# A change to a kernel

A Trainium2 kernel in raw Bass. Each change is traced through the code before it is run; then its result is given, and at the end why.

## The inputs

The reference program's inputs, by name, type and shape:

~~~text
x: float32 [2, 512, 512]
ctx_512: float32 [2, 1024, 128]
g_xattn: float32 [1]
g_ffn: float32 [1]
L0_xattn_Wq: float32 [2048, 512]
L0_xattn_w_kc_q: float32 [16, 128, 384]
L0_xattn_w_kc_kv: float32 [16, 128, 128]
L0_xattn_W_qr: float32 [16, 384, 64]
L0_xattn_W_kr: float32 [16, 128, 64]
L0_xattn_Wo: float32 [512, 2048]
L0_ffn_w1: float32 [2048, 512]
L0_ffn_g1: float32 [512]
L0_ffn_w2: float32 [2048, 512]
L0_ffn_g2: float32 [512]
L0_ffn_w3: float32 [512, 2048]
L0_ffn_g3: float32 [2048]
~~~

## The kernel

This version passes the check below. Parts that the changes do not touch are left out, as marked.

~~~python
from contextlib import ExitStack
import numpy as np
import concourse.bass as bass
from concourse import mybir
ALU = mybir.AluOpType
ACT = mybir.ActivationFunctionType
F32 = mybir.dt.float32
F32R = mybir.dt.float32r
BF16 = mybir.dt.bfloat16
FP8 = mybir.dt.float8e4
I32 = mybir.dt.int32
I16 = mybir.dt.int16
AX_X = mybir.AxisListType.X
P = 128
BATCH, SEQ, DIM = 2, 512, 512
LCTX, DC = 1024, 128
HEADS, HK, DCQ, R = 16, 128, 384, 64
FF = 2048
TOK = BATCH * SEQ
TT = TOK // P
ST = SEQ // P
LT = LCTX // P
DT = DIM // P
# ... lines 24 to 27 left out
WPARTS = 4
WHALF = FF // 2
# ... lines 30 to 34 left out
SCORE_STEP = {3: (1, 1), 7: (2, 0)}
# ... lines 36 to 47 left out
    {0: ("m",), 2: ("a",), 4: ("out", 3, 0), 5: ("out", 3, 1), 6: ("b", 0)},
    {0: ("b", 1), 2: ("q", 0), 4: ("out", 0, 0), 5: ("out", 0, 1)},
    {0: ("k", 0, 0), 1: ("k", 0, 1), 4: ("out", 1, 0), 5: ("out", 1, 1)},
    {0: ("k", 1, 0), 1: ("q", 1), 2: ("k", 1, 1), 4: ("out", 2, 0), 5: ("out", 2, 1)},
# ... lines 52 to 57 stand in the diff
        behind = task[0] in ("m", "a", "k", "q")
        return not (first and before or last and behind)
    early = last and w == 3
    return {c - early: task for c, task in SIDE[w].items() if wanted(task)}
PROLOGUE_TASKS = [("m",), ("a",), ("k", 0, 0), ("k", 0, 1), ("q", 0, 0), ("q", 0, 1), ("q", 1), ("k", 1, 0), ("k", 1, 1)]
CTX_BANK = 3
PRO_BANK = (0, 1, CTX_BANK, 0, 2, 0, CTX_BANK, 0, CTX_BANK)
PRO_INDEX = {t: i for i, t in enumerate(PROLOGUE_TASKS)}
WARM_PRODUCTS = 11
LN1_GROUPS = (slice(0, 2), slice(2, 4), slice(4, 8))
def orders(first, last):
    seq = [t for w in range(4) for _, t in sorted(side_tasks(w, first, last).items())]
    skip = 2 if first else 0
    return {t: i + skip for i, t in enumerate(seq)}
def task_before(variant, w, c):
    if c == 0 and w == 0:
        return None
    return side_tasks(w if c else w - 1, variant == "first", variant == "last").get((c - 1) % LT)
ORDER = {"first": orders(True, False), "mid": orders(False, False), "last": orders(False, True)}
# ... lines 77 to 86 stand in the diff
    return HI_PER_PAIR * p + (HI_BASE + HI_ORDER[variant][task])
BANKS = 3
PLACES = 51
def bank_users(first, last):
    users = []
    for w in range(4):
        side = side_tasks(w, first, last)
# ... lines 94 to 98 left out
USERS = {v: bank_users(v == "first", v == "last") for v in ("first", "mid", "last")}
PLACE0 = {"first": PLACES - 1 - len(USERS["first"]), "mid": 0, "last": 0}
PLACE = {v: {u: PLACE0[v] + i for i, u in enumerate(us)} for v, us in USERS.items()}
assert len(USERS["mid"]) <= PLACES and USERS["first"][-3:] == USERS["mid"][-3:]
def bank_of(variant, user):
    return PLACE[variant][user] % BANKS
def bank_before(variant, user):
    at = PLACE[variant][user] - BANKS
    if at < PLACE0[variant]:
        if variant == "first":
            return None, False
        at += PLACES
        mid = USERS["mid"]
        return (mid[at], True) if at < len(mid) else (None, False)
    return USERS[variant][at - PLACE0[variant]], False
def build(nc, A):
    with ExitStack() as ctx:
        def sb(name, shape, dt=F32):
            return ctx.enter_context(nc.sbuf_tensor(name, shape, dt))
        def pst(name, shape, dt=F32):
            return ctx.enter_context(nc.psum_tensor(name, shape, dt))
        def sem(name):
            return ctx.enter_context(nc.semaphore(name))
# ... lines 122 to 127 stand in the diff
        silu_warm = small[:, 24:25]
        w_mean = small[:, 48:51]
        w_eps = small[:, 51:54]
        W_INV = 54
# ... lines 132 to 144 left out
        f_scr = small[:, 190:208]
        ln2_rstd = small[:, 208:216]
        ln2_nbias = small[:, 216:224]
# ... lines 148 to 157 stand in the diff
        k_lo = sa("k_lo", [P, BATCH, LCTX], F32R)
        q_hi = sa("q_hi", [P, BATCH, SEQ], F32R)
        q_lo = sa("q_lo", [P, BATCH, SEQ], F32R)
        wq_s = sa("wq_s", [P, 2, DIM])
# ... lines 162 to 169 stand in the diff
        wkr_s = sa("wkr_s", [P, 2, R])
        kv_hi = sa("kv_hi", [P, BATCH, LT, DC], F32R)
        kv_lo = sa("kv_lo", [P, BATCH, LT, DC], F32R)
        et_hi = sa("et_hi", [P, ET_RING, NF], F32R)
        et_lo = sa("et_lo", [P, ET_RING, NF], F32R)
        ctx_hi = sa("ctx_hi", [P, 2, SEQ], F32R)
        ctx_lo = sa("ctx_lo", [P, 2, SEQ], F32R)
        b_hi = sa("b_hi", [P, 2, DIM], F32R)
        b_lo = sa("b_lo", [P, 2, DIM], F32R)
        wkv_s = sa("wkv_s", [P, 2, DC])
        wo_s = sa("wo_s", [P, 2, DIM])
# ... lines 181 to 184 left out
        q12T = sb("q12T", [P, 2, 2, DT, P], BF16)
# ... lines 186 to 189 left out
        h_f = sb("h_f", [P, 2, FF])
        hg = sb("hg", [P, 2, FF])
        junk_h = sb("junk_h", [P, FF])
        qn3 = sb("qn3", [P, 2, FF], I16)
        q3T = sb("q3T", [P, 2, FF // P, P], BF16)
# ... lines 195 to 213 left out
        XT_BANK = (ps_s4[:, 0, :], ps_s4[:, 1, :], ps_b[:, 1, :], ps_b[:, 2, :], ps_ctx[:, :], ps_b[:, 1, :], ps_b[:, 2, :], ps_b[:, 0, :])
        KVT_BANK = (ps_s4[:, 2, :], ps_s4[:, 3, :], ps_b[:, 1, :], ps_b[:, 2, :])
        xn = E[:, 1, :, :].rearrange("p a b -> p (a b)").rearrange("p (t d) -> p t d", d=DIM)
# ... lines 217 to 222 stand in the diff
        ld_const, ld_gate = sem("ld_const"), sem("ld_gate")
        ld_qw, ld_kr, ld_bw, ld_g, ld_g3 = (sem(n) for n in ("ld_qw", "ld_kr", "ld_bw", "ld_g", "ld_g3"))
        ld_w = [sem("ld_w0"), sem("ld_w1")]
        dve_pro, pow_done, xnt_psum, xnt_copied = (sem(n) for n in ("dve_pro", "pow_done", "xnt_psum", "xnt_copied"))
        xn_dve, xn_pool = sem("xn_dve"), sem("xn_pool")
        kv0_front, kv0_back, kv1_ready = (sem(n) for n in ("kv0_front", "kv0_back", "kv1_ready"))
# ... lines 229 to 234 stand in the diff
        scores_done, max_done, exp_done, inv_done, scaled = (
            sem(n) for n in ("scores_done", "max_done", "exp_done", "inv_done", "scaled"))
        et_done, ethi_done, et_split, pv_done, ctxhi_done, ctx_done = (
            sem(n) for n in ("et_done", "ethi_done", "et_split", "pv_done", "ctxhi_done", "ctx_done"))
        pool_passed, pe_passed, dve_passed, act_passed = (sem(n) for n in ("pool_passed", "pe_passed", "dve_passed", "act_passed"))
        w_taken, w_total, mean_chain, w_tanh_ready = (
            sem(n) for n in ("w_taken", "w_total", "mean_chain", "w_tanh_ready"))
        x_dram = A["x"].rearrange("(t p) d -> p t d", p=P)
        out_dram = A["out"].rearrange("(t p) d -> p t d", p=P)
        ctx_dram = A["ctx"].rearrange("(b p l) d -> p b l d", p=P, b=BATCH)
        trig_dram = A["trig"].rearrange("c (p l) d -> p c l d", p=P)
        block = ctx.enter_context(nc.Block())
        LAST_SIDE = SIDE_PER_PAIR * 7 + SIDE_BASE + len(ORDER["last"])
        def rope_parts(eng, b, ls):
            half = DC // 2
            def pairs(x, lo, hi):
                return x[:, b, ls, lo:hi].rearrange("p l (i two) -> p l i two", two=2)
            def table(c, lo, hi):
                n = (hi - lo) // 2
                return trig[:, c, ls, lo // 2:hi // 2].rearrange("p l (i o) -> p l i o", o=1)\
                    .broadcast_to([P, ls.stop - ls.start, n, 2])
            return (lambda: eng.tensor_tensor(pairs(rot, 0, half), pairs(kv_raw, half, DC), table(1, 0, half), ALU.mult),
                    lambda: eng.tensor_tensor(pairs(rot, half, DC), pairs(kv_raw, 0, half), table(1, half, DC), ALU.mult),
                    lambda: eng.tensor_tensor(pairs(kv_raw, 0, DC), pairs(kv_raw, 0, DC), table(0, 0, DC), ALU.mult),
                    lambda: eng.tensor_tensor(kv_raw[:, b, ls, :], kv_raw[:, b, ls, :], rot[:, b, ls, :], ALU.add))
        FRONT, BACK, WHOLE = slice(0, LT // 2), slice(LT // 2, LT), slice(0, LT)
        def is0(p):
            return isinstance(p, int) and p == 0
# ... lines 263 to 266 left out
        y_ready, yg_ready, yam_ready, yms_ready, yrms_ready, yfac_chain, q12_ready, ydeq_ready = (
            sem(n) for n in ("y_ready", "yg_ready", "yam_ready", "yms_ready", "yrms_ready",
                             "yfac_chain", "q12_ready", "ydeq_ready"))
        t12_done, q12T_ready, gate_done, up_done, sil_done, h_done, hg_done, ham_ready = (
            sem(n) for n in ("t12_done", "q12T_ready", "gate_done", "up_done", "sil_done", "h_done", "hg_done",
                             "ham_ready"))
        hms_ready, hms_scaled, hrms_ready, hfac_chain, q3_ready, t3_done, et_free = (
            sem(n) for n in ("hms_ready", "hms_scaled", "hrms_ready", "hfac_chain", "q3_ready",
                             "t3_done", "et_free"))
        hdeq_ready, q3_half, hsq_done = sem("hdeq_ready"), sem("q3_half"), sem("hsq_done")
        mm3_done, side_read, stored, ffn_chain, atanh_dve, atanh_act, ln2_var, ln2_done, ln2_bias = (
            sem(n) for n in ("mm3_done", "side_read", "stored", "ffn_chain", "atanh_dve", "atanh_act", "ln2_var",
# ... lines 279 to 310 left out
        def ffn_sp(sp):
# ... lines 312 to 316 left out
            with sp.Fori(0, TT) as t:
                sp.wait_ge(side_read, t + (SIDE_READ0 + 1))
                sp.dma_start(out_dram[:, bass.ds(t, 1), :], x_sb[:, bass.ds(t, 1), :]).then_inc(stored, 16)
# ... lines 320 to 340 left out
        def hidden_root(pool, t, k):
# ... lines 342 to 344 left out
            nc.gpsimd.tensor_scalar(ms, ms, 1.0 / FF, RMS_EPS, ALU.mult, ALU.add).then_inc(hms_scaled, 1)
# ... lines 346 to 400 left out
        def ffn_pe_early(pe, w, c):
            if (w, c) in TURN_AT:
                if TURN_AT[w, c][0] < 0:
                    pe.wait_ge(exp_done, ST * UNITS)
# ... lines 405 to 472 left out
        def norm_act(act, t, k):
# ... lines 474 to 476 left out
            nc.scalar.activation(y_f[:, k, :], x_tile(t + 2), ACT.Identity, bias=small[:, bass.ds(t + 218, 1)],
                                 scale=small[:, bass.ds(t + 210, 1)]).then_inc(y_ready, 1)
# ... lines 479 to 484 left out
        def turned_rows(act, t, k):
            act.wait_ge(t12_done, t + 2)
            copy_act(q12T[:, 1 - k, :, :, :].rearrange("p i c s -> p (i c s)"), t12_bank(t).bitcast(I16)).then_inc(q12T_ready, 1)
        def hidden_square(act, t, k):
# ... lines 489 to 491 left out
            nc.scalar.activation(junk_h[:, :], h_f[:, k, :], ACT.Square, accum_out=h_ms[:, k:k + 1]).then_inc(hms_ready, 1)
# ... lines 493 to 503 left out
        def ffn_act(act):
            t3 = ps_et.rearrange("p a b -> p (a b)").bitcast(I16).rearrange("p (a c) -> p a c", a=2)
            def step(t, k, mm=False, norm=False, turn=False, quant=False, out=False):
                if norm and t > 2:
                    norm_act(act, t, k)
                for c in range(HC):
# ... lines 510 to 515 left out
                    if out and c in T3_AT:
                        a = T3_AT.index(c)
                        act.wait_ge(t3_done, 2 * t + (a - 3))
                        copy_act(q3T[:, k, 8 * a:8 * a + 8, :].rearrange("p c s -> p (c s)"), t3[:, a, :]).then_inc(et_free, 1)
# ... lines 520 to 536 left out
            def square_part(c):
# ... lines 538 to 540 left out
                nc.scalar.activation(junk_h[:, c * NF:(c + 1) * NF], h_f[:, LAST % 2, c * NF:(c + 1) * NF], ACT.Square,
                                     accum_out=h_sq4[:, c:c + 1]).then_inc(hsq_done, 1)
# ... lines 543 to 548 left out
            def copy_half(t, a):
                act.wait_ge(t3_done, 2 * t + (a + 1))
                copy_act(q3T[:, t % 2, 8 * a:8 * a + 8, :].rearrange("p c s -> p (c s)"), t3[:, a, :]).then_inc(et_free, 1)
# ... lines 552 to 565 left out
        def ln2_stats(dve, i):
            tiles = range(TT)[LN2_GROUPS[i]]
            if i < 3:
                dve.wait_ge(side_freed, side_index(7, "last", ("out", i, 1)) + 1)
# ... lines 570 to 651 left out
        def dve_last_outs(dve):
            for s in range(2):
                dve.wait_ge(side_done, LAST_SIDE + s + 1)
                x = x_sb[:, 6 + s, :]
                nc.vector.scalar_tensor_tensor(x, ps_b[:, s % 3, :], g_tanh[:, 0:1], x, ALU.mult, ALU.add)\
                    .then_inc(side_freed if s == 0 else side_read, 1)
# ... lines 658 to 691 left out
        def ffn_dve(dve):
# ... lines 693 to 709 left out
            def step(t, k, mm=False, norm=False, turn=False, quant=False, out=False):
# ... lines 711 to 760 left out
                if out and not (isinstance(t, int) and t == LAST):
# ... lines 762 to 778 left out
        def halves_before(p, mode):
            return SUM_HALVES * p if mode == "sum" else QUANT_HALVES * p + (SUM_HALVES - QUANT_HALVES) * SUM_PAIRS
        def load_q(sp, p):
            sp.dma_start(wkcq_s[:, :, :, :], A["wkcqT"][bass.ds(p, 1)].rearrange("o q h t k -> q (o h) t k")).then_inc(ld_qw, 16)
            sp.dma_start(wqr_s[:, :, :, :], A["wqr"][bass.ds(p, 1)].rearrange("o q h t r -> q (o h) t r")).then_inc(ld_qw, 16)
        def load_wq(sp, p):
            sp.dma_start(wq_s[:, :, :], A["wq"][bass.ds(p, 1)].rearrange("o h k d -> k (o h) d")).then_inc(ld_wq, 16)
        def load_kr(sp, p):
            sp.dma_start(wkr_s[:, :, :], A["wkr"][bass.ds(p, 1)].rearrange("o h d r -> d (o h) r")).then_inc(ld_kr, 16)
# ... lines 788 to 793 stand in the diff
            if variant != "last":
                sp.wait_ge(side_done, 2 if is0(p) else SIDE_PER_PAIR * p + (SIDE_BASE - SIDE_PER_PAIR + ORDER["mid"][("a",)] + 1))
                load_q(sp, p + 1)
# ... lines 797 to 799 left out
            if not is0(p):
                sp.wait_ge(side_done, SIDE_PER_PAIR * p + (SIDE_BASE - SIDE_PER_PAIR + ORDER["mid"][("b", 1)] + 1))
                load_bw(sp, p)
            if mode is None:
                return
            if is0(p):
# ... lines 806 to 828 stand in the diff
            for p in range(4, 7):
                sp_pair(sp, p, "mid", "quant")
            sp_pair(sp, 7, "last", None)
            ffn_sp(sp)
        def pool_scale(pool, p, w, t):
            e = E[:, w % 2, t, :]
            k = (w % 2) * ST + t
            pool.wait_ge(inv_done, 16 * p + (4 * w + t + 1))
            pool.sem_inc(pool_passed, 1)
            nc.gpsimd.tensor_scalar(e, e, rowinv[:, k:k + 1], 1.0, ALU.mult, ALU.mult).then_inc(scaled, 1)
        def pool_unit(pool, p, w, last=False):
            for t in range(ST):
                pool_scale(pool, p, w, t)
                if last:
                    ffn_pool_early(pool, t)
        def pool_pair(pool, p, last=False):
            for w in range(4 - last):
                if last and w == 2:
                    ln2_root(pool, 0)
                pool_unit(pool, *next_unit(p, w), last=last and w == 2)
        @block.gpsimd
        def _(pool):
            pool.dma_start(g_raw[:, 0:1], A["g_x"].partition_broadcast(P)).then_inc(ld_gate, 16)
            pool.dma_start(g_raw[:, 1:2], A["g_f"].partition_broadcast(P)).then_inc(ld_gate, 16)
            def root(i):
                cols = LN1_GROUPS[i]
                pool.wait_ge(ln_var, i + 1)
                nc.gpsimd.tensor_tensor(ln_rstd[:, cols], ln_eps[:, cols], minus_half[:, cols], ALU.pow).then_inc(pow_done, 1)
            def normed_row(t):
# ... lines 858 to 864 stand in the diff
            turn_a()
            turn_b().then_inc(rope_pool, 1)
            pool.wait_ge(rope_pool, 1)
# ... lines 868 to 880 stand in the diff
            normed_row(6)
            normed_row(7)
            pool.wait_ge(rope_pool, 4)
            add().then_inc(kv1_ready, 1)
            for t in range(ST):
                pool_scale(pool, 0, 0, t)
            pool_pair(pool, 0)
            with pool.Fori(1, 7) as p:
                pool_pair(pool, p)
            pool_pair(pool, 7, last=True)
            ffn_pool(pool)
        def out_matmuls(into, u, s):
            for h in range(2):
                cols = slice((2 * s + h) * P, (2 * s + h + 1) * P)
                nc.tensor.matmul(into, ctx_hi[:, u % 2, cols], b_hi[:, h, :], start=(h == 0), stop=False)
                nc.tensor.matmul(into, ctx_lo[:, u % 2, cols], b_hi[:, h, :], start=False, stop=False)
                last = nc.tensor.matmul(into, ctx_hi[:, u % 2, cols], b_lo[:, h, :], start=False, stop=(h == 1))
            return last
        def query_rows(task):
            return slice(0, SEQ) if len(task) == 2 else slice(task[2] * SEQ // 2, (task[2] + 1) * SEQ // 2)
        def prologue_bank(i):
            return ps_ctx[:, :] if PRO_BANK[i] == CTX_BANK else ps_b[:, PRO_BANK[i], :]
        def side_matmuls(pe, p, variant, task, into, at=None):
            kind = task[0]
            q = p if at is not None else p + 1
            if kind == "m":
                pe.wait_ge(ld_qw, 32 * q + 32)
                if at is not None:
                    pe.wait_ge(mz_zeroed, 1)
                for h in range(2):
                    for t in range(QT):
                        rhs = wqr_s[:, h, t, :].rearrange("p (o r) -> p o r", o=1).broadcast_to([P, 2, R])
                        last = nc.tensor.matmul(into[:, h * P:(h + 1) * P].rearrange("p (o r) -> p o r", o=2),
                                                wkcq_s[:, h, t, :], rhs, start=(t == 0), stop=(t == QT - 1))
            elif kind == "a":
                pe.wait_ge(side_freed, 1 if at is not None else side_index(p, variant, ("m",)) + 1)
                pe.wait_ge(ld_wq, 16 * q + 16)
                for c in range(DT):
                    for h in range(2):
                        last = nc.tensor.matmul(into[:, c * P:(c + 1) * P], wq_s[:, h, c * P:(c + 1) * P],
                                                mz[:, h, :], start=(h == 0), stop=(h == 1))
            elif kind == "k":
                _, b, j = task
                pe.wait_ge(wk_ready, 1 if at is not None else p + 2)
                if at is not None:
                    pe.wait_ge(kvt_ready, 2 * b + j + 1)
                cols = slice(j * NF, (j + 1) * NF)
                wh = wk_hi[:, :, :].rearrange("p a r -> p (a r)")
                wl = wk_lo[:, :, :].rearrange("p a r -> p (a r)")
                nc.tensor.matmul(into, wh, kvT_hi[:, b, cols], start=True, stop=False)
                nc.tensor.matmul(into, wl, kvT_hi[:, b, cols], start=False, stop=False)
                last = nc.tensor.matmul(into, wh, kvT_lo[:, b, cols], start=False, stop=True)
            elif kind == "q":
                b, rows = task[1], query_rows(task)
# ... lines 935 to 945 stand in the diff
                last = nc.tensor.matmul(into, wkv_s[:, h, :], wo_s[:, h, :], start=True, stop=True)
            else:
                _, u, s = task
                if u == 0 and s == 0:
                    pe.wait_ge(side_freed, side_index(p, variant, ("b", 1)) + 1)
                pe.wait_ge(ctx_done, 4 * p if u == 3 else 4 * p + u + 1)
                last = out_matmuls(into, u, s)
            last.then_inc(side_done, 1)
        def score_matmuls(pe, p, w, s):
            if not (is0(p) and w == 0 and s == 0):
                pe.wait_ge(exp_done, 16 * p + (4 * w + 2 * s))
            b, half = divmod(w, 2)
            rows = slice((2 * half + s) * P, (2 * half + s + 1) * P)
            for j in range(2):
                cols = slice(j * NF, (j + 1) * NF)
                for i, (q, k) in enumerate(((q_hi, k_hi), (q_hi, k_lo), (q_lo, k_hi))):
                    for h in range(HEADS_AT_ONCE):
                        head = slice(h * R, (h + 1) * R)
                        last = nc.tensor.matmul(ps_s[:, h, cols], q[head, b, rows], k[head, b, cols],
# ... lines 965 to 967 left out
        def pv_matmuls(pe, p, w, c):
            pe.wait_ge(et_split, 32 * p + (8 * w + c + 1))
            if c == 0 and not (is0(p) and w == 0):
# ... lines 971 to 976 left out
        def wait_bank(pe, p, variant, user):
            before, earlier = bank_before(variant, user)
            if before is None:
                if variant == "first" and bank_of(variant, user) == 0:
                    pe.wait_ge(side_freed, PRO_INDEX["k", 1, 0] + 1)
            elif before[0] == "turn":
                pe.wait_ge(et_split, 32 * p + (8 * before[1] + before[2] + 1 - (32 if earlier else 0)))
            elif earlier:
                pe.wait_ge(side_freed, side_index(p, "mid", before) + (1 - SIDE_PER_PAIR))
            else:
                pe.wait_ge(side_freed, side_index(p, variant, before) + 1)
        mean_psum = ps_b[:, (PLACES - 1) % BANKS, 0:24]
        def mean_matmul(pe):
# ... lines 990 to 992 left out
            pe.wait_ge(side_freed, side_index(3, "mid", before) + 1)
            nc.tensor.matmul(mean_psum, minus_half[:, 0:1].broadcast_to([P, P]), w_sum, start=True, stop=True).then_inc(w_total, 1)
        def pe_pair(pe, p, variant, mean=False):
            for w in range(4):
                tasks = side_tasks(w, variant == "first", variant == "last")
                for c in range(LT):
                    if c == 0:
                        pe.wait_ge(scaled, 16 * p + (4 * w + 4))
                    if is0(p) and w == 0 and c == 1:
                        pe.wait_ge(side_freed, len(PROLOGUE_TASKS))
# ... lines 1003 to 1005 left out
                    into = ps_b[:, bank_of(variant, ("turn", w, c)), :]
# ... lines 1007 to 1010 left out
                    ahead, half = SCORE_STEP.get(c, (4, 0))
                    if w + ahead < (4 if variant == "last" else 6) and ahead < 4:
                        if (w + ahead, half) == (2, 0) and not is0(p):
                            pe.wait_ge(side_freed, side_index(p, "mid", max(BATCH1, key=ORDER["mid"].get)) + (1 - SIDE_PER_PAIR))
                        elif (w + ahead, half) == (4, 0):
                            pe.wait_ge(side_freed, side_index(p, variant, max(BATCH0, key=ORDER[variant].get)) + 1)
# ... lines 1017 to 1025 left out
        def pe_last_out(pe, s):
            if s == 0:
                pe.wait_ge(et_split, LT * UNITS)
                pe.wait_ge(ctx_done, UNITS)
                pe.wait_ge(side_freed, LAST_SIDE)
            out_matmuls(ps_b[:, s % 3, :], 3, s).then_inc(side_done, 1)
        @block.tensor
        def _(pe):
            def task(i):
                side_matmuls(pe, 0, "first", PROLOGUE_TASKS[i], prologue_bank(i), at=i)
            def turn_kv(g, into):
                b, half = divmod(g, 2)
                pe.wait_ge(kv1_ready if b else (kv0_front, kv0_back)[half], 1)
                for l in range(4):
                    last = nc.tensor.transpose(into[:, l * P:(l + 1) * P], kv_raw[:, b, 4 * half + l, :], ident[:, :])
                last.then_inc(kvt_psum, 1)
            def turn_x(t, into):
                ready, count = {0: (xn_dve, 1), 1: (xn_dve, 2), 2: (xn_pool, 1), 3: (xn_pool, 2),
                                4: (xn_dve, 3), 5: (xn_dve, 4), 6: (xn_pool, 3), 7: (xn_pool, 4)}[t]
                pe.wait_ge(ready, count)
                for c in range(DT):
                    last = nc.tensor.transpose(into[:, c * P:(c + 1) * P], xn[:, t, c * P:(c + 1) * P], ident[:, :])
                last.then_inc(xnt_psum, 1)
            pe.wait_ge(mz_zeroed, 1)
            for _ in range(WARM_PRODUCTS):
# ... lines 1051 to 1061 stand in the diff
            turn_x(2, XT_BANK[2])
            pe.wait_ge(side_freed, 5)
            score_matmuls(pe, 0, 0, 0)
            turn_x(3, XT_BANK[3])
            task(5)
            turn_x(4, XT_BANK[4])
            score_matmuls(pe, 0, 0, 1)
            pe.wait_ge(xnt_copied, 4)
            turn_x(5, XT_BANK[5])
            turn_x(6, XT_BANK[6])
            pe.wait_ge(side_freed, 6)
            turn_x(7, XT_BANK[7])
            pe.wait_ge(xnt_copied, 6)
            turn_kv(2, KVT_BANK[2])
            pe.wait_ge(xnt_copied, 7)
# ... lines 1077 to 1080 left out
            pe.wait_ge(side_freed, 7)
            task(8)
            pe_pair(pe, 0, "first")
            with pe.Fori(1, 4) as p:
                pe_pair(pe, p, "mid")
            mean_matmul(pe)
            for p in range(4, 7):
                pe_pair(pe, p, "mid", mean=True)
# ... lines 1089 to 1092 left out
        def copy_act(out, in_):
            return nc.scalar.activation(out, in_, ACT.Copy)
        def side_high(act, p, variant, task, bank_in, at=None):
            idx = side_index(p, variant, task) if at is None else at
            act.wait_ge(side_done, idx + 1)
            kind = task[0]
            if kind == "k":
                _, b, j = task
                cols = slice(j * NF, (j + 1) * NF)
                last = copy_act(k_hi[:, b, cols], bank_in)
# ... lines 1103 to 1111 stand in the diff
                act.wait_ge(kv0_back, 1)
            else:
                act.wait_ge(kv1_ready, 1)
            copy_act(kv_hi[:, b, :, :], kv_raw[:, b, :, :]).then_inc(kvhi_ready, 1)
        def wk_high(act, ready):
            act.wait_ge(ld_kr, ready)
            copy_act(wk_hi[:, :, :], wkr_s[:, :, :]).then_inc(wkhi_ready, 1)
        def exp_tile(act, p, w, t):
            act.wait_ge(max_done, 16 * p + (4 * w + t + 1))
            k = (w % 2) * ST + t
            nc.scalar.activation(E[:, w % 2, t, :], ps_s[:, t % 2, :], ACT.Exp, bias=negmax[:, k:k + 1],
                                 accum_out=rowsum[:, k:k + 1]).then_inc(exp_done, 1)
        def ctx_high(act, p, w):
            act.wait_ge(pv_done, 32 * p + (8 * w + 8))
            copy_act(ctx_hi[:, w % 2, :], ps_ctx[:, :]).then_inc(ctxhi_done, 1)
        def sum_half(act, p, g):
            j, half = divmod(g, 2)
            if not (is0(p) and g == 0):
# ... lines 1130 to 1136 stand in the diff
            if g == 0:
                act.wait_ge(mean_chain, 4)
            act.wait_ge(ld_w[half], 8 * halves_before(p, "quant") + 16 * (j + 1))
            act.sem_inc(act_passed, 1)
            nc.scalar.activation(w_stage[:, half, :], w_stage[:, half, :], ACT.Tanh, scale=small[:, bass.ds(p + (W_INV - SUM_PAIRS), 1)])\
                .then_inc(w_tanh_ready, 1)
        def act_pair(act, p, variant, mode):
            g = 0
            for w in range(4):
                for c in range(LT):
                    if c == CTX_STEP and w:
                        ctx_high(act, p, w - 1)
                    elif c == CTX_STEP and variant != "first":
                        ctx_high(act, p - 1, 3)
                    task = task_before(variant, w, c)
                    if task and task[0] in HI_KINDS:
                        side_high(act, p, variant, task, ps_b[:, bank_of(variant, task), :])
                    act.wait_ge(et_done, 32 * p + (8 * w + c + 1))
                    copy_act(et_hi[:, c % ET_RING, :], ps_b[:, bank_of(variant, ("turn", w, c)), :]).then_inc(ethi_done, 1)
                    if c in EXP_STEP and not (variant == "last" and w == 3):
                        exp_tile(act, *next_unit(p, w), EXP_STEP[c])
                    if (w, c) == WK_AT and variant != "last":
# ... lines 1159 to 1164 stand in the diff
                    if c in TANH_STEPS[w] and mode == "quant":
                        tanh_half(act, p, g)
                        g += 1
                    if variant == "last":
# ... lines 1169 to 1176 stand in the diff
            def task(i):
                side_high(act, 0, "first", PROLOGUE_TASKS[i], prologue_bank(i), at=i)
            def kvt_high(g):
                b, half = divmod(g, 2)
                act.wait_ge(kvt_psum, g + 1)
# ... lines 1182 to 1193 stand in the diff
            xnt_copy(3)
            exp_tile(act, 0, 0, 0)
            exp_tile(act, 0, 0, 1)
# ... lines 1197 to 1201 left out
            kvt_high(2)
            kvt_high(3)
# ... lines 1204 to 1209 left out
            act_pair(act, 0, "first", "sum")
            with act.Fori(1, 4) as p:
                act_pair(act, p, "mid", "sum")
            for p in range(4, 7):
                act_pair(act, p, "mid", "quant")
            act_pair(act, 7, "last", None)
            silu(act, 0, 0, 3)
            ctx_high(act, 7, 3)
            ffn_act(act)
        def lo_part(out, full, hi):
# ... lines 1220 to 1234 stand in the diff
                last = lo_part(k_lo[:, b, cols], bank_in, k_hi[:, b, cols])
            elif kind == "q":
                rows = query_rows(task)
                last = lo_part(q_lo[:, task[1], rows], bank_in[:, 0:rows.stop - rows.start], q_hi[:, task[1], rows])
            elif kind == "b":
                last = lo_part(b_lo[:, task[1], :], bank_in, b_hi[:, task[1], :])
            else:
# ... lines 1242 to 1247 stand in the diff
        def wk_low(dve, ready):
            dve.wait_ge(wkhi_ready, ready)
            lo_part(wk_lo[:, :, :], wkr_s[:, :, :], wk_hi[:, :, :]).then_inc(wk_ready, 1)
        def max_tile(dve, p, w, t):
            dve.wait_ge(scores_done, 16 * p + (4 * w + t + 1))
            k = (w % 2) * ST + t
            nc.vector.tensor_reduce(negmax[:, k:k + 1], ps_s[:, t % 2, :], AX_X, ALU.max, negate=True).then_inc(max_done, 1)
        def inv_tile(dve, p, w, t):
            dve.wait_ge(exp_done, 16 * p + (4 * w + t + 1))
            k = (w % 2) * ST + t
            nc.vector.reciprocal(rowinv[:, k:k + 1], rowsum[:, k:k + 1]).then_inc(inv_done, 1)
        def ctx_low(dve, p, w):
            dve.wait_ge(ctxhi_done, 4 * p + (w + 1))
            lo_part(ctx_lo[:, w % 2, :], ps_ctx[:, :], ctx_hi[:, w % 2, :]).then_inc(ctx_done, 1)
        def round_half(dve, p, g):
            j, half = divmod(g, 2)
# ... lines 1264 to 1269 stand in the diff
        def dve_pair(dve, p, variant, mode):
            g = 0
            for w in range(4):
                scores = not (variant == "last" and w == 3)
                for c in range(LT):
# ... lines 1275 to 1277 left out
                    elif c == CTX_STEP and variant != "first":
# ... lines 1279 to 1285 left out
                    lo_part(et_lo[:, c % ET_RING, :], ps_b[:, bank_of(variant, ("turn", w, c)), :], et_hi[:, c % ET_RING, :])\
# ... lines 1287 to 1292 left out
                    if c in MAX_STEP and scores:
                        max_tile(dve, *next_unit(p, w), MAX_STEP[c])
                    if (w, c) == WK_AT and variant != "last":
# ... lines 1296 to 1301 stand in the diff
                    if variant == "last":
                        ffn_dve_early(dve, w, c)
        @block.vector
        def _(dve):
# ... lines 1306 to 1312 left out
            def stats(i):
                cols = LN1_GROUPS[i]
                for t in range(TT)[cols]:
                    if t % 2 == 0:
                        dve.wait_ge(ld_x[t // 2], 16)
                    last = nc.vector.bn_stats(ln_st[:, t, :], x_sb[:, t, :])
                link(last)
                for t in range(TT)[cols]:
                    last = nc.vector.bn_aggr(ln_mv[:, t, :], ln_st[:, t, :])
                link(last)
                nc.vector.tensor_scalar(ln_eps[:, cols], ln_mv[:, cols, 1], LN_EPS, None, ALU.add).then_inc(ln_var, 1)
            def negbias(i):
                cols = LN1_GROUPS[i]
                dve.wait_ge(pow_done, i + 1)
                nc.vector.scalar_tensor_tensor(ln_nbias[:, cols], ln_mv[:, cols, 0], -1.0, ln_rstd[:, cols], ALU.mult, ALU.mult)\
                    .then_inc(ln_bias, 1)
            def normed_row(t):
                nc.vector.tensor_scalar(xn[:, t, :], x_sb[:, t, :], ln_mv[:, t, 0:1], ln_rstd[:, t:t + 1],
                                        ALU.subtract, ALU.mult).then_inc(xn_dve, 1)
            def task(i):
                side_low(dve, 0, "first", PROLOGUE_TASKS[i], prologue_bank(i), at=i, hi_at=i - 2)
            def kvt_low(g):
                b, hf = divmod(g, 2)
# ... lines 1336 to 1345 stand in the diff
            turn_a()
            link(turn_b())
# ... lines 1348 to 1360 stand in the diff
            max_tile(dve, 0, 0, 0)
            max_tile(dve, 0, 0, 1)
            negbias(2)
            normed_row(4)
            inv_tile(dve, 0, 0, 0)
            normed_row(5)
# ... lines 1367 to 1379 left out
            dve_pair(dve, 0, "first", "sum")
            with dve.Fori(1, 4) as p:
                dve_pair(dve, p, "mid", "sum")
# ... lines 1383 to 1385 left out
            nc.vector.tensor_scalar(w_mean, w_mean, -2.0 / (DIM * FF), None, ALU.mult).then_inc(mean_chain, 1)
# ... lines 1387 to 1429 left out
~~~

## The check

Each version is built for the chip and then run in the instruction-level simulator with its race detector on. The run must end, and the outputs must be finite and agree with the reference within bounds. A version can fail by a data race, a semaphore race, a deadlock, NaN or inf, wrong values, a read of memory that it has not written, or a refusal by the build. The simulator fills memory that was never written with NaN and refuses most reads of bytes that still belong to an earlier tile.

## Change 1, to the kernel above

~~~diff
--- before.py
+++ after.py
@@ -52,6 +52,8 @@
 ]
 WK_AT = (1, 1)
 KV1_AT = (1, 6)
+XN_AT = ((0, 2), (0, 6), (1, 3), (1, 7))
+XN_LOAD_PAIR = 5
 def side_tasks(w, first, last):
     def wanted(task):
         before = task[:2] == ("out", 3)
@@ -77,10 +79,10 @@
 BATCH0, BATCH1 = ([("q", b), ("k", b, 0), ("k", b, 1)] for b in range(BATCH))
 SIDE_PER_PAIR = len(ORDER["mid"])
 SIDE_BASE = len(PROLOGUE_TASKS) - 2
-HI_KINDS = ("q", "k", "b")
+HI_KINDS = ("a", "q", "k", "b")
 HI_ORDER = {v: {t: i for i, t in enumerate([t for t in o if t[0] in HI_KINDS])} for v, o in ORDER.items()}
 HI_PER_PAIR = len(HI_ORDER["mid"])
-HI_BASE = sum(t[0] in HI_KINDS for t in PROLOGUE_TASKS)
+HI_BASE = sum(t[0] in HI_KINDS and t[0] != "a" for t in PROLOGUE_TASKS)
 def side_index(p, variant, task):
     return SIDE_PER_PAIR * p + (SIDE_BASE + ORDER[variant][task])
 def hi_index(p, variant, task):
@@ -122,6 +124,12 @@
         ident = sb("ident", [P, P])
         x_sb = sb("x_sb", [P, TT, DIM])
         small = sb("small", [P, 256])
+        with ExitStack() as place:
+            place.enter_context(nc.sbuf_tensor("first_matrix", [P, WPARTS, FF], FP8))
+            xnT1 = place.enter_context(nc.sbuf_tensor("xnT1", [P, 2, DT, SEQ], F32R))
+        with ExitStack() as place:
+            place.enter_context(nc.sbuf_tensor("first_matrices", [P, 2 * WPARTS, FF], FP8))
+            xnT1_full = place.enter_context(nc.sbuf_tensor("xnT1_full", [P, DT, SEQ], F32))
         wq8 = sb("wq8", [P, 3 * WPARTS, FF], FP8)
         E = sb("E", [P, 2, ST, LCTX])
         w_sum = small[:, 0:24]
@@ -148,10 +156,15 @@
         ln2_eps = small[:, 224:232]
         ln_nbias = small[:, 248:256]
         ln2_mv = small[:, 232:248].rearrange("p (t c) -> p t c", c=2)
+        with ExitStack() as place:
+            place.enter_context(nc.sbuf_tensor("xnT_high_place", [P, DT, SEQ], F32))
+            xnT0_full = place.enter_context(nc.sbuf_tensor("xnT0_full", [P, DT, SEQ], F32))
+        with ExitStack() as place:
+            xnT_load = place.enter_context(nc.sbuf_tensor("xnT_load", [P, 2 * DT * SEQ], F32))
         att = ExitStack()
         def sa(name, shape, dt=F32):
             return att.enter_context(nc.sbuf_tensor(name, shape, dt))
-        xnT = sa("xnT", [P, DT, TOK])
+        xnT = sa("xnT", [P, 2, DT, SEQ], F32R)
         kvT_hi = sa("kvT_hi", [P, BATCH, LCTX], F32R)
         kvT_lo = sa("kvT_lo", [P, BATCH, LCTX], F32R)
         k_hi = sa("k_hi", [P, BATCH, LCTX], F32R)
@@ -162,8 +175,10 @@
         wkcq_s = sa("wkcq_s", [P, 2, QT, HK])
         wqr_s = sa("wqr_s", [P, 2, QT, R])
         w_stage = sa("w_stage", [P, 2, WHALF])
-        w_neg = sa("w_neg", [P, WHALF], BF16)
-        a_sb = sa("a_sb", [P, DT, P])
+        with ExitStack() as place:
+            a_full = place.enter_context(nc.sbuf_tensor("a_full", [P, DT, P], F32))
+        a_hi = sa("a_hi", [P, DT, P], F32R)
+        a_lo = sa("a_lo", [P, DT, P], F32R)
         mz = sa("mz", [P, 2, P])
         wk_hi = sa("wk_hi", [P, 2, R], F32R)
         wk_lo = sa("wk_lo", [P, 2, R], F32R)
@@ -217,6 +232,8 @@
         early = wq8[:, :, :].rearrange("p a b -> p (a b)").bitcast(F32)
         kv_raw = early[:, 0:BATCH * LCTX].rearrange("p (b l d) -> p b l d", b=BATCH, d=DC)
         rot = early[:, BATCH * LCTX:2 * BATCH * LCTX].rearrange("p (b l d) -> p b l d", b=BATCH, d=DC)
+        XNT, XNT_FULL = (xnT, xnT1), (xnT0_full, xnT1_full)
+        xn_dram = nc.dram_tensor("xn_split", (BATCH, P, 2 * DT * SEQ), F32, kind="Internal").ap()
         trig = w_stage[:, 0, 0:LT * DC].rearrange("p (c l d) -> p c l d", c=2, d=DC // 2)
         ld_x = [sem("ld_x" + str(i)) for i in range(TT // 2)]
         ld_ctx, ld_trig, ld_wq = [sem("ld_ctx0"), sem("ld_ctx1")], sem("ld_trig"), sem("ld_wq")
@@ -229,6 +246,7 @@
         ln_var, ln_bias, rope_pool, kvlo_ready = (sem(n) for n in ("ln_var", "ln_bias", "rope_pool", "kvlo_ready"))
         kvhi_ready, kvt_psum, kvthi_ready, kvt_ready = (
             sem(n) for n in ("kvhi_ready", "kvt_psum", "kvthi_ready", "kvt_ready"))
+        xn_high, xn_split, xn_kept, ld_xn = (sem(n) for n in ("xn_high", "xn_split", "xn_kept", "ld_xn"))
         gate_ready, mz_zeroed = sem("gate_ready"), sem("mz_zeroed")
         side_done, side_hi, side_freed = sem("side_done"), sem("side_hi"), sem("side_freed")
         wkhi_ready, wk_ready = sem("wkhi_ready"), sem("wk_ready")
@@ -788,6 +806,10 @@
         def load_bw(sp, p):
             sp.dma_start(wkv_s[:, :, :], A["wkv"][bass.ds(p, 1)].rearrange("o h k d -> k (o h) d")).then_inc(ld_bw, 16)
             sp.dma_start(wo_s[:, :, :], A["woT"][bass.ds(p, 1)].rearrange("o h k d -> k (o h) d")).then_inc(ld_bw, 16)
+        def load_xn(sp, p, b):
+            sp.wait_ge(xn_kept, 16 * BATCH)
+            sp.wait_ge(side_done, side_index(p, "mid", ("q", 1 - b)) + 1)
+            sp.dma_start(xnT_load[:, :], xn_dram[b]).then_inc(ld_xn, 16)
         def sp_pair(sp, p, variant, mode):
             if is0(p):
                 load_bw(sp, p)
@@ -806,23 +828,31 @@
                 for ready in (kv0_front, kv0_back, kv1_ready):
                     sp.wait_ge(ready, 1)
             for g in range(SUM_HALVES if mode == "sum" else QUANT_HALVES):
+                if is0(p) and g == 4:
+                    for b in range(BATCH):
+                        sp.wait_ge(xn_split, 2 * b + 2)
+                        sp.dma_start(xn_dram[b], XNT[b].rearrange("p i c s -> p (i c s)").bitcast(F32)).then_inc(xn_kept, 16)
+                if isinstance(p, int) and p >= XN_LOAD_PAIR and g == 3:
+                    load_xn(sp, p, 1)
                 if not (is0(p) and g < 2):
                     sp.wait_ge(w_taken, halves_before(p, mode) + (g - 1))
                 j, half = divmod(g, 2)
                 row = p + WPARTS * j if mode == "sum" else WPARTS * p + (j - WPARTS * SUM_PAIRS)
                 sp.dma_start(w_stage[:, half, :], A["wffn"][bass.ds(row, 1), :, half * WHALF:(half + 1) * WHALF]
                              .rearrange("o p f -> p (o f)")).then_inc(ld_w[half], 16)
+            if isinstance(p, int) and p == XN_LOAD_PAIR:
+                load_xn(sp, p, 0)
         @block.sync
         def _(sp):
             def load_x(i):
                 sp.dma_start(x_sb[:, 2 * i:2 * i + 2, :], x_dram[:, 2 * i:2 * i + 2, :]).then_inc(ld_x[i], 16)
+            sp.dma_start(trig, trig_dram).then_inc(ld_trig, 16)
             load_x(0)
-            sp.dma_start(trig, trig_dram).then_inc(ld_trig, 16)
             sp.wait_ge(ld_qw, 32)
             load_x(1)
+            sp.dma_start(kv_raw[:, 1, :, :], ctx_dram[:, 1, :, :]).then_inc(ld_ctx[1], 16)
             load_x(2)
             load_x(3)
-            sp.dma_start(kv_raw[:, 1, :, :], ctx_dram[:, 1, :, :]).then_inc(ld_ctx[1], 16)
             sp_pair(sp, 0, "first", "sum")
             with sp.Fori(1, 4) as p:
                 sp_pair(sp, p, "mid", "sum")
@@ -858,7 +888,6 @@
                 pool.wait_ge(ln_bias, 1 if t < ST else 2)
                 nc.gpsimd.tensor_scalar(xn[:, t, :], x_sb[:, t, :], ln_rstd[:, t:t + 1], ln_nbias[:, t:t + 1],
                                         ALU.mult, ALU.add).then_inc(xn_pool, 1)
-            root(0)
             pool.wait_ge(ld_ctx[0], 16)
             pool.wait_ge(ld_trig, 16)
             turn_a, turn_b, scale, add = rope_parts(nc.gpsimd, 0, BACK)
@@ -868,13 +897,14 @@
             scale().then_inc(rope_pool, 1)
             pool.wait_ge(rope_pool, 2)
             add().then_inc(kv0_back, 1)
-            root(1)
-            normed_row(2)
-            normed_row(3)
+            root(0)
             pool.wait_ge(ld_ctx[1], 16)
             turn_a, turn_b, scale, add = rope_parts(nc.gpsimd, 1, WHOLE)
             turn_a()
             turn_b().then_inc(rope_pool, 1)
+            root(1)
+            normed_row(2)
+            normed_row(3)
             pool.wait_ge(rope_pool, 3)
             scale().then_inc(rope_pool, 1)
             root(2)
@@ -935,11 +965,22 @@
                 if at is not None:
                     pe.wait_ge(side_freed, 2)
                     pe.wait_ge(xnt_copied, (b * SEQ + rows.stop) // P)
-                elif b == 0:
-                    pe.wait_ge(side_freed, side_index(p, variant, ("a",)) + 1)
-                for c in range(DT):
-                    last = nc.tensor.matmul(into[:, 0:rows.stop - rows.start], a_sb[:, c, :],
-                                            xnT[:, c, b * SEQ + rows.start:b * SEQ + rows.stop], start=(c == 0), stop=(c == DT - 1))
+                    for c in range(DT):
+                        last = nc.tensor.matmul(into[:, 0:rows.stop - rows.start], a_full[:, c, :],
+                                                XNT_FULL[b][:, c, rows], start=(c == 0), stop=(c == DT - 1))
+                else:
+                    if b == 0:
+                        pe.wait_ge(side_freed, side_index(p, variant, ("a",)) + 1)
+                    if variant == "first":
+                        pe.wait_ge(xn_split, 2 * b + 2)
+                    reloaded = isinstance(p, int) and p >= XN_LOAD_PAIR
+                    if reloaded and (p, b) != (XN_LOAD_PAIR, 0):
+                        pe.wait_ge(ld_xn, 16 * (2 * (p - XN_LOAD_PAIR) + b))
+                    x = XNT[0 if reloaded else b]
+                    for c in range(DT):
+                        nc.tensor.matmul(into, a_hi[:, c, :], x[:, 0, c, :], start=(c == 0), stop=False)
+                        nc.tensor.matmul(into, a_lo[:, c, :], x[:, 0, c, :], start=False, stop=False)
+                        last = nc.tensor.matmul(into, a_hi[:, c, :], x[:, 1, c, :], start=False, stop=(c == DT - 1))
             elif kind == "b":
                 h = task[1]
                 pe.wait_ge(ld_bw, 32 * p + 32)
@@ -1051,11 +1092,11 @@
                 nc.tensor.matmul(ps_ctx[:, 0:2 * P], mz[:, 0, :], mz[:, :, :].rearrange("p a b -> p (a b)"), start=True, stop=True)
             task(0)
             pe.wait_ge(ld_const, 16)
-            turn_x(0, XT_BANK[0])
-            turn_x(1, XT_BANK[1])
             turn_kv(0, KVT_BANK[0])
             turn_kv(1, KVT_BANK[1])
             task(1)
+            turn_x(0, XT_BANK[0])
+            turn_x(1, XT_BANK[1])
             task(2)
             task(3)
             task(4)
@@ -1103,9 +1144,20 @@
             elif kind == "q":
                 rows = query_rows(task)
                 last = copy_act(q_hi[:, task[1], rows], bank_in[:, 0:rows.stop - rows.start])
+            elif kind == "a":
+                last = copy_act(a_hi[:, :, :].rearrange("p c r -> p (c r)"), bank_in)
             else:
                 last = copy_act(b_hi[:, task[1], :], bank_in)
             last.then_inc(side_hi, 1)
+        def xn_half(i):
+            b, h = divmod(i, 2)
+            part = slice(h * DT // 2, (h + 1) * DT // 2)
+            return tuple(x.rearrange("p c s -> p (c s)") for x in (XNT[b][:, 0, part, :], XNT[b][:, 1, part, :], XNT_FULL[b][:, part, :]))
+        def xn_high_part(act, i):
+            hi, _, full = xn_half(i)
+            if i == 2:
+                act.wait_ge(kv1_ready, 1)
+            copy_act(hi, full).then_inc(xn_high, 1)
         def kv_high(act, b):
             if b == 0:
                 act.wait_ge(kv0_front, 1)
@@ -1130,7 +1182,7 @@
                 act.wait_ge(w_taken, halves_before(p, "sum") + g)
             act.wait_ge(ld_w[half], 8 * halves_before(p, "sum") + 16 * (j + 1))
             at = p * 2 + (8 * j + half)
-            nc.scalar.activation(w_neg[:, :], w_stage[:, half, :], ACT.Abs, accum_out=w_sum[:, bass.ds(at, 1)])\
+            nc.scalar.activation(w_stage[:, half, :], w_stage[:, half, :], ACT.Abs, accum_out=w_sum[:, bass.ds(at, 1)])\
                 .then_inc(w_taken, 1)
         def tanh_half(act, p, g):
             j, half = divmod(g, 2)
@@ -1159,6 +1211,8 @@
                         wk_high(act, 16 * p + 32)
                     if (w, c) == KV1_AT and variant == "first":
                         kv_high(act, 1)
+                    if (w, c) in XN_AT and variant == "first":
+                        xn_high_part(act, XN_AT.index((w, c)))
                     if c in SUM_STEPS[w] and mode == "sum":
                         sum_half(act, p, g)
                         g += 1
@@ -1169,8 +1223,8 @@
                         ffn_act_early(act, w, c)
         @block.scalar
         def _(act):
+            act.dma_start(kv_raw[:, 0, :, :], ctx_dram[:, 0, :, :]).then_inc(ld_ctx[0], 16)
             act.dma_start(ident[:, :], A["ident"]).then_inc(ld_const, 16)
-            act.dma_start(kv_raw[:, 0, :, :], ctx_dram[:, 0, :, :]).then_inc(ld_ctx[0], 16)
             load_q(act, 0)
             load_kr(act, 0)
             load_wq(act, 0)
@@ -1182,12 +1236,13 @@
                 copy_act(kvT_hi[:, b, half * NF:(half + 1) * NF], KVT_BANK[g]).then_inc(kvthi_ready, 1)
             def xnt_copy(t):
                 act.wait_ge(xnt_psum, t + 1)
-                copy_act(xnT[:, :, t * P:(t + 1) * P], XT_BANK[t].rearrange("p (c s) -> p c s", c=DT)).then_inc(xnt_copied, 1)
+                b, rows = t // ST, slice(t % ST * P, (t % ST + 1) * P)
+                copy_act(XNT_FULL[b][:, :, rows], XT_BANK[t].rearrange("p (c s) -> p c s", c=DT)).then_inc(xnt_copied, 1)
             wk_high(act, 16)
+            kvt_high(0)
+            kvt_high(1)
             xnt_copy(0)
             xnt_copy(1)
-            kvt_high(0)
-            kvt_high(1)
             for i in (2, 3, 4):
                 task(i)
             xnt_copy(2)
@@ -1220,15 +1275,17 @@
             return nc.vector.tensor_tensor(out, full, hi.bitcast(F32), ALU.subtract)
         def side_low(dve, p, variant, task, bank_in, at=None, hi_at=None):
             kind = task[0]
-            if kind in HI_KINDS:
+            if kind in HI_KINDS and not (kind == "a" and at is not None):
                 dve.wait_ge(side_hi, (hi_index(p, variant, task) if at is None else hi_at) + 1)
             else:
                 dve.wait_ge(side_done, (side_index(p, variant, task) if at is None else at) + 1)
             if kind == "m":
                 nc.vector.tensor_copy(mz[:, 0, 0:R], bank_in[:, 0:R])
                 last = nc.vector.tensor_copy(mz[:, 1, R:P], bank_in[:, P:P + R])
+            elif kind == "a" and at is not None:
+                last = nc.vector.tensor_copy(a_full[:, :, :].rearrange("p c r -> p (c r)"), bank_in)
             elif kind == "a":
-                last = nc.vector.tensor_copy(a_sb[:, :, :].rearrange("p c r -> p (c r)"), bank_in)
+                last = lo_part(a_lo[:, :, :].rearrange("p c r -> p (c r)"), bank_in, a_hi[:, :, :].rearrange("p c r -> p (c r)"))
             elif kind == "k":
                 _, b, j = task
                 cols = slice(j * NF, (j + 1) * NF)
@@ -1242,6 +1299,10 @@
                 x = x_sb[:, 2 * task[1] + task[2], :]
                 last = nc.vector.scalar_tensor_tensor(x, bank_in, g_tanh[:, 0:1], x, ALU.mult, ALU.add)
             last.then_inc(side_freed, 1)
+        def xn_low_part(dve, i):
+            hi, lo, full = xn_half(i)
+            dve.wait_ge(xn_high, i + 1)
+            lo_part(lo, full, hi).then_inc(xn_split, 1)
         def kv_low(dve, b):
             dve.wait_ge(kvhi_ready, b + 1)
             lo_part(kv_lo[:, b, :, :], kv_raw[:, b, :, :], kv_hi[:, b, :, :]).then_inc(kvlo_ready, 1)
@@ -1264,6 +1325,9 @@
             rounded = halves_before(p, "quant") - SUM_HALVES * SUM_PAIRS
             dve.wait_ge(w_tanh_ready, rounded + (g + 1))
             dve.wait_ge(w_taken, halves_before(p, "quant") + g)
+            if p == XN_LOAD_PAIR and g == 0:
+                dve.wait_ge(side_done, side_index(p - 1, "mid", ("q", 1)) + 1)
+                dve.wait_ge(xn_kept, 16 * BATCH)
             dve.sem_inc(dve_passed, 1)
             nc.vector.tensor_scalar(wq8[:, WPARTS * (p - SUM_PAIRS) + j, half * WHALF:(half + 1) * WHALF], w_stage[:, half, :],
                                     MAGIC, MAGIC, ALU.add, ALU.subtract, saturate=False).then_inc(w_taken, 1)
@@ -1296,6 +1360,8 @@
                         wk_low(dve, p + 2)
                     if (w, c) == KV1_AT and variant == "first":
                         kv_low(dve, 1)
+                    if (w, c) in XN_AT and variant == "first":
+                        xn_low_part(dve, XN_AT.index((w, c)))
                     if quant:
                         round_half(dve, p, g)
                         g += 1
@@ -1336,10 +1402,6 @@
                 cols = slice(hf * NF, (hf + 1) * NF)
                 dve.wait_ge(kvthi_ready, g + 1)
                 lo_part(kvT_lo[:, b, cols], KVT_BANK[g], kvT_hi[:, b, cols]).then_inc(kvt_ready, 1)
-            stats(0)
-            dve.wait_ge(pow_done, 1)
-            normed_row(0)
-            normed_row(1)
             dve.wait_ge(ld_ctx[0], 16)
             dve.wait_ge(ld_trig, 16)
             turn_a, turn_b, scale, add = rope_parts(nc.vector, 0, FRONT)
@@ -1348,13 +1410,17 @@
             link(scale())
             add().then_inc(kv0_front, 1)
             task(0)
-            stats(1)
+            stats(0)
             wk_low(dve, 1)
             kvt_low(0)
+            dve.wait_ge(pow_done, 1)
+            normed_row(0)
+            normed_row(1)
             kvt_low(1)
+            task(1)
+            stats(1)
+            task(2)
             negbias(1)
-            task(1)
-            task(2)
             task(3)
             task(4)
             stats(2)
~~~

### Trace

1. Hunks, in order.
   - Constants `XN_AT`, `XN_LOAD_PAIR`.
   - `HI_KINDS` gains "a"; `HI_BASE` excludes it.
   - Aliases `xnT1`, `xnT1_full`, `xnT0_full`, `xnT_load`, `a_full`; `xnT` reshaped.
   - `w_neg` and `a_sb` go; `a_hi`, `a_lo` come.
   - DRAM `xn_split`; semaphores `xn_high`, `xn_split`, `xn_kept`, `ld_xn`.
   - SP: `load_xn`, the spill at g == 4, prologue DMA order.
   - Pool: roots and rows moved among the rope steps.
   - PE: q as three products; prologue order.
   - ACT: "a" high part, `xn_high_part`, in-place Abs, DMA and copy order.
   - DVE: "a" low part, `xn_low_part`, a wait in `round_half`, prologue order.

2. Addresses. `wq8` is 12*2048 = 24576 B. `first_matrix` covers 0..8192, so `xnT1` (2*4*512*4 = 16384 B) is 8192..24576, exactly inside. `xnT1_full` starts at 16384, which is the low half of `xnT1`. `xnT0_full` is likewise the low half of `xnT`, and `xnT_load` covers all of it. `a_full` (2048 B) lies on `a_hi`. Removed: 2048 (`w_neg`) + 2048 (`a_sb`); added: 2048 + 2048. `xnT` stays 16384 B, so later overlays do not move.

3. Does `xnT1` hit live prologue data? `kv_raw` is floats 0..2047, bytes 0..8192, untouched. `rot` is bytes 8192..16384, the high half. Writes there begin at `xn_high_part` i = 2, after `act.wait_ge(kv1_ready, 1)`, the Pool add that last reads batch 1. Batch 0's `rot` readers signalled `kv0_front` and `kv0_back`; PE waited on both and ACT on `kvt_psum`. `xnT1_full` is beyond `rot`. Closed.

4. Is the in-place low part safe? `lo` and `full` share bytes element by element, and both have the same dense shape [P, 1024]. DVE waits `xn_high` i+1. Prologue readers of `XNT_FULL` are q tasks 4, 5, 6. PE passes c = 1 of pair 0 only after `side_freed` 9; ACT at (0,2) has waited `et_done` 3, later on PE. So reads are finished and ACT's own `xnt_copy` writes are ordered through PE. Closed.

5. Who supplies the F32R operands? ACT copies write `xnT[:,0]` and `a_hi`; DVE `lo_part` writes the low ones. In the first pair PE waits `xn_split` 2*b+2: q0 at (1,2) needs parts 0 and 1, made at (0,2) and (0,6); q1 at (3,1) needs parts made by (1,7). All precede in step order, so no cycle. Mid q tasks have two fields, hence 512 rows, and `into` is 512 columns.

6. Counts of `side_hi`. Prologue: ACT performs tasks 2..8, seven; `HI_BASE` counts q (3) + k (4) = 7. `hi_at=i-2` still fits, and prologue "a" takes the `side_done` path and `a_full`. In pair 0 "a" is first in `HI_ORDER`, so DVE waits 8, and ACT's first pair increment is "a" at c = 3. Mid pairs hold nine: a, two b, two q, four k; last holds b0, b1 at offset 0, 1. Closed.

7. Could `a_hi` be overwritten under PE? ACT waits `side_done` of the new "a", which follows the previous (q,1) in PE order; the Trainium skill's TensorE page states that matmuls complete in program order. DVE's `a_lo` follows `side_hi`. PE's q0 waits `side_freed` of "a", incremented after the low part. ACT's read of the bank precedes DVE's by `side_hi`, so no PSUM collision.

8. Spill. SP at g == 4 of pair 0 waits `xn_split` 2 then 4, and each DMA adds 16 to `xn_kept`. All users wait 32, the total, so sharing is sound. Does SP's block starve ACT? It needs `sum_half` g = 4 after (1,7); `at = p*2 + (8*j+half)` with 24 columns gives six halves. `SUM_STEPS` is among lines left out, so the placement cannot be read. Within one step `xn_high_part` precedes the sum, which helps. SP's other pair 0 loads precede the loop.

9. Reload counts. p = 5, b = 0 uses the resident `xnT`. At g == 3, SP waits `xn_kept` 32 and `side_done` of (q,0) of pair 5, loads batch 1, `ld_xn` 16; PE's (5,1) waits 16*(0+1) = 16. After the loop SP waits (q,1), loads batch 0, 32; (6,0) waits 32. At p = 6 g == 3 batch 1 gives 48, and (6,1) waits 48. One DMA is in flight at a time. Pair 7 has no q. Pairs 1 to 3 carry a register p, so `reloaded` is False.

10. Does the g == 3 wait hang pair 5? It needs PE past (1,2). ACT's tanh of g = 3 stalls only if placed before PE gets there; eight halves over four windows suggest window 1's second, but `TANH_STEPS` is left out. The final load waits (3,1), which needs no later SP load.

11. `wq8` overwrite. p = 4 writes rows 0..3, bytes 0..8192. p = 5 writes from 8192; DVE at g = 0 waits `side_done` of pair 4's (q,1) and `xn_kept` 32, so PE and the spill are through. p = 6 follows in order. Closed.

12. Prologue cycle hunt. Pool: `kv0_back`, root(0) needs `ln_var` 1, from DVE stats(0) after task(0), which needs only PE task(0). DVE normed rows need `pow_done` 1. PE turns kv 0 and 1, does task(1) (needs `side_freed` 1), then x 0, 1. ACT takes kvt first, matching. DVE stats(1) precedes task(2); root(1) needs `ln_var` 2; negbias(1) needs `pow_done` 2; Pool rows 2, 3 need `ln_bias` 1; PE turn_x(2) comes after tasks 2..4. No loop. `rope_pool` still runs 1, 2, 3, 4.

13. Banks in that order: XT 0, 1 and KVT 0, 1 are `ps_s4` 0..3, and scores wait `side_freed` 5, after `kvt_low` and `xnt_copied` 2. Task 3 reuses `ps_b` 0 after `side_freed` 1. Closed.

14. In-place Abs: `w_stage` is refilled only after `w_taken`, so nothing else reads the result. ACT accepts fp32 SBUF output there.

15. Weighing: no fault stands in the printed lines. The riskiest new access is the reuse of `wq8` under `xnT1`, closed by DVE's `side_done` and `xn_kept` waits in `round_half`. The remaining doubt is a hang at the SP waits, dependent on step tables not printed. A pass is forecast.

Verdict before the run: it passes the check (chance of passing: 80 in 100).

### Result

The version read memory that it had not written, or went out of bounds.

~~~text
RuntimeError: Attempt to read data for sbuf tensor xnT (id: 18) accessed memory that's potentially conflicting with
  - xnT_load (line 163, 
~~~

## Trying a fix

The message refuses a read through `xnT` because its bytes conflict with `xnT_load`, the alias declared at the message's line 163; the text is cut there. `load_xn` writes `xnT_load[:, :]`, which covers all 16384 bytes of `xnT`. In pair 5, `("q", 1)` waits for `ld_xn` 16 and then reads `XNT[0]`, which is `xnT`. The count is right, but the bytes were last written under the other name. Step 2 checked addresses, not names. The other aliases are read under the name that wrote them, or their bytes are wholly rewritten by the later tensor first: `a_full` by `a_hi`, the full forms by the split parts. The repair here is to let the DMA write `xnT` itself. The spill already uses such a float32 view of `XNT[b]`, so the load can use it too.

~~~diff
--- before.py
+++ after.py
@@ -160,6 +160,4 @@
             place.enter_context(nc.sbuf_tensor("xnT_high_place", [P, DT, SEQ], F32))
             xnT0_full = place.enter_context(nc.sbuf_tensor("xnT0_full", [P, DT, SEQ], F32))
-        with ExitStack() as place:
-            xnT_load = place.enter_context(nc.sbuf_tensor("xnT_load", [P, 2 * DT * SEQ], F32))
         att = ExitStack()
         def sa(name, shape, dt=F32):
@@ -810,5 +808,5 @@
             sp.wait_ge(xn_kept, 16 * BATCH)
             sp.wait_ge(side_done, side_index(p, "mid", ("q", 1 - b)) + 1)
-            sp.dma_start(xnT_load[:, :], xn_dram[b]).then_inc(ld_xn, 16)
+            sp.dma_start(XNT[0].rearrange("p i c s -> p (i c s)").bitcast(F32), xn_dram[b]).then_inc(ld_xn, 16)
         def sp_pair(sp, p, variant, mode):
             if is0(p):
~~~

The reload and the matmuls now name one tensor, with the same 4096 floats per partition, so the refusal goes. Waits, counts and addresses stay, and the removed alias took no space of its own. The risk is the build: an F32R matmul operand gets a writer that stores it as F32, though the values were rounded before the spill. A later fault may also have been hidden. Chance of passing: 57 in 100.

The patched version passed the check.

The run confirms that the refusal goes once the reload names `xnT`, and that the check accepts the F32 view in this DMA from the Internal `xn_dram` as a writer of `xnT`, the risk that the forecast named. It does not show what a chip does, since the patched version was not run there. The patch only quiets the check: the same DMA puts the same bytes at the same addresses under the same waits. Only the alias is given up, and no other printed place needs mending.

## Why change 1 failed

The rule is the check's own: most reads of bytes that belong to another tensor are refused, this matmul's among them, even where the address and the data are right. Before the change one name served: ACT's `xnt_copy` wrote `xnT`, PE read `xnT`, and no DMA wrote it.

On a chip (not run), the old DMA would put the split bits at the same addresses, and PE waits for the full `ld_xn` count: only the checker objects.

The trace in hindsight. Step 5 is incomplete. It asked who supplies the F32R operands and answered "ACT copies write `xnT[:,0]` and `a_hi`; DVE `lo_part` writes the low ones". For `xnT` that holds until pair 5's `("q", 1)`; the third writer, the reload, was left out. Step 9 counted `ld_xn` correctly as 16, 32, 48, but that settles only when the bytes arrive, not under which name.

Setting `xnT_load[:, :]` in `load_xn` beside `XNT[0 if reloaded else b]` in `side_matmuls` would have shown a write and a read with different names and no write of `xnT` between them.

Step 15 put the main risk on `wq8` and on a hang; neither is what the message reports. Its sentence "no fault stands in the printed lines" is also false, since both the write and the read are printed in the diff.

To carry over. When a change lays a second tensor name over a buffer, list for every read the last writer by name, reload DMAs included; a correct semaphore count does not satisfy a checker that tracks ownership by tensor.
